# Second layer, stored-weight groups: the query-key product and the attention factors move from SBUF into the query PSUM bank

A Trainium2 kernel in raw Bass, reviewed for correctness before it was run.

## The reference

~~~python
import numpy as np
import jax
import jax.numpy as jnp
def _softmax(x, axis=-1):
    return jax.nn.softmax(x, axis=axis)
def _gelu(x):
    return jax.nn.gelu(x, approximate=True)
def _silu(x):
    return jax.nn.silu(x)
def _sigmoid(x):
    return jax.nn.sigmoid(x)
def _layernorm(x, axis=-1, eps=1e-05):
    m = jnp.mean(x, axis=axis, keepdims=True)
    v = jnp.var(x, axis=axis, keepdims=True)
    return (x - m) / jnp.sqrt(v + eps)
def _scatter_add(tgt, idx, src, axis=0):
    return tgt.at[idx].add(src)
def _segment_sum(src, seg, n):
    return jax.ops.segment_sum(src, seg, n)
kernel_name = 'mk_gnn_resnorm_d2_gnn_r32_9cefbe'
def setup_inputs(seed: int=0):
    np.random.seed(seed)
    _w = jnp.asarray
    def _rec_inputs():
        import jax
        import jax.numpy as jnp
        _gk = jax.random.key(seed)
        x = -0.0003713 + 1 * jax.random.normal(jax.random.fold_in(_gk, 1), (3125, 128), jnp.float32)
        _s = jax.random.randint(jax.random.fold_in(_gk, 2), (50000,), 0, 3125, jnp.int32)
        _d = jax.random.randint(jax.random.fold_in(_gk, 3), (50000,), 0, 3125, jnp.int32)
        _loop = jnp.arange(3125, dtype=jnp.int32)
        src = jnp.concatenate([_s, _d, _loop])
        dst = jnp.concatenate([_d, _s, _loop])
        _o = jnp.argsort(dst, stable=True)
        src = src[_o]
        dst = dst[_o]
        edge_attr_32 = 0.000189758 + 1.00013 * jax.random.normal(jax.random.fold_in(_gk, 12), (103125, 32), jnp.float32)
        edge_attr_64 = -8.16379e-05 + 0.999858 * jax.random.normal(jax.random.fold_in(_gk, 13), (103125, 64), jnp.float32)
        edge_weight = jax.random.uniform(jax.random.fold_in(_gk, 15), (103125,), jnp.float32, 0.0, 1)
        return (x, src, dst, edge_attr_32, edge_attr_64, edge_weight)
    x, src, dst, edge_attr_32, edge_attr_64, edge_weight = _rec_inputs()
    def _L0_gnn_setup():
        import jax, jax.numpy as jnp
        import numpy as np
        N_NODES = 3125
        N_EDGES = 50000
        D_IN = 128
        D_OUT = 128
        key = jax.random.key(seed)
        k1, k2, k3 = jax.random.split(key, 3)
        x = jax.random.normal(k1, (N_NODES, D_IN), dtype=jnp.float32)
        edge_index = jax.random.randint(k2, (2, N_EDGES), 0, N_NODES, dtype=jnp.int64)
        limit = float(np.sqrt(6.0 / (D_IN + D_OUT)))
        weight = jax.random.uniform(k3, (D_IN, D_OUT), dtype=jnp.float32, minval=-limit, maxval=limit)
        bias = jnp.zeros((D_OUT,), dtype=jnp.float32)
        return {'x': x, 'edge_index': edge_index, 'weight': weight, 'bias': bias}
    _L0_gnn_all = _L0_gnn_setup()
    _L0_gnn_in = {k: v for k, v in _L0_gnn_all.items() if k in ('weight', 'bias')}
    del _L0_gnn_all
    def _L1_gnn_setup():
        import jax, jax.numpy as jnp
        import numpy as np
        N_NODES = 3125
        N_EDGES = 50000
        D = 128
        H = 8
        HD = D // H
        RAD_IN, SPH_IN, HID = (64, 32, 256)
        AVG_NUM_NEIGHBORS = 16.0
        def _mlp(x, w0, b0, w1, b1):
            return jax.nn.silu(x @ w0 + b0) @ w1 + b1
        key = jax.random.key(seed)
        ks = jax.random.split(key, 16)
        def glorot(k, shape):
            fan_in, fan_out = (shape[0], shape[1])
            s = jnp.sqrt(2.0 / (fan_in + fan_out))
            return jax.random.normal(k, shape, dtype=jnp.float32) * s
        return {'node_feats': jax.random.normal(ks[0], (N_NODES, D), dtype=jnp.float32), 'edge_feats': jax.random.normal(ks[1], (N_EDGES, RAD_IN), dtype=jnp.float32), 'chi_scalar': jax.random.normal(ks[2], (N_EDGES, SPH_IN), dtype=jnp.float32), 'cutoffs': jax.random.uniform(ks[3], (N_EDGES,), dtype=jnp.float32), 'senders': jax.random.randint(ks[4], (N_EDGES,), 0, N_NODES, dtype=jnp.int32), 'receivers': jax.random.randint(ks[5], (N_EDGES,), 0, N_NODES, dtype=jnp.int32), 'rad_w0': glorot(ks[6], (RAD_IN, HID)), 'rad_b0': jnp.zeros((HID,), jnp.float32), 'rad_w1': glorot(ks[7], (HID, D)), 'rad_b1': jnp.zeros((D,), jnp.float32), 'sph_w0': glorot(ks[8], (SPH_IN, HID)), 'sph_b0': jnp.zeros((HID,), jnp.float32), 'sph_w1': glorot(ks[9], (HID, D)), 'sph_b1': jnp.zeros((D,), jnp.float32), 'wq': glorot(ks[10], (D, D)), 'wk': glorot(ks[11], (D, D)), 'wv': glorot(ks[12], (D, D))}
    _L1_gnn_all = _L1_gnn_setup()
    _L1_gnn_in = {k: v for k, v in _L1_gnn_all.items() if k in ('rad_w0', 'rad_b0', 'rad_w1', 'rad_b1', 'sph_w0', 'sph_b0', 'sph_w1', 'sph_b1', 'wq', 'wk', 'wv')}
    del _L1_gnn_all
    return {'x': x, 'src': src, 'dst': dst, 'edge_attr_32': edge_attr_32, 'edge_attr_64': edge_attr_64, 'edge_weight': edge_weight, 'L0_gnn_weight': _L0_gnn_in['weight'], 'L0_gnn_bias': _L0_gnn_in['bias'], 'L1_gnn_rad_w0': _L1_gnn_in['rad_w0'], 'L1_gnn_rad_b0': _L1_gnn_in['rad_b0'], 'L1_gnn_rad_w1': _L1_gnn_in['rad_w1'], 'L1_gnn_rad_b1': _L1_gnn_in['rad_b1'], 'L1_gnn_sph_w0': _L1_gnn_in['sph_w0'], 'L1_gnn_sph_b0': _L1_gnn_in['sph_b0'], 'L1_gnn_sph_w1': _L1_gnn_in['sph_w1'], 'L1_gnn_sph_b1': _L1_gnn_in['sph_b1'], 'L1_gnn_wq': _L1_gnn_in['wq'], 'L1_gnn_wk': _L1_gnn_in['wk'], 'L1_gnn_wv': _L1_gnn_in['wv']}
def reference(x, src, dst, edge_attr_32, edge_attr_64, edge_weight, L0_gnn_weight, L0_gnn_bias, L1_gnn_rad_w0, L1_gnn_rad_b0, L1_gnn_rad_w1, L1_gnn_rad_b1, L1_gnn_sph_w0, L1_gnn_sph_b0, L1_gnn_sph_w1, L1_gnn_sph_b1, L1_gnn_wq, L1_gnn_wk, L1_gnn_wv):
    import jax
    import jax.numpy as jnp
    def _L0_gnn_ref(x, edge_index, weight, bias):
        import jax, jax.numpy as jnp
        import numpy as np
        N_NODES = 3125
        N_EDGES = 50000
        D_IN = 128
        D_OUT = 128
        num_nodes = x.shape[0]
        src = edge_index[0]
        dst = edge_index[1]
        deg = jax.ops.segment_sum(jnp.ones_like(src, dtype=x.dtype), src, num_segments=num_nodes)
        deg_safe = jnp.where(deg > 0, deg, jnp.ones_like(deg))
        deg_inv_sqrt = jnp.where(deg > 0, jax.lax.rsqrt(deg_safe), jnp.zeros_like(deg))
        norm = deg_inv_sqrt[src] * deg_inv_sqrt[dst]
        h = x @ weight
        msgs = norm[:, None] * h[src]
        out = jax.ops.segment_sum(msgs, dst, num_segments=num_nodes)
        return out + bias
    def _L1_gnn_ref(node_feats, edge_feats, chi_scalar, cutoffs, senders, receivers, rad_w0, rad_b0, rad_w1, rad_b1, sph_w0, sph_b0, sph_w1, sph_b1, wq, wk, wv):
        import jax, jax.numpy as jnp
        import numpy as np
        N_NODES = 3125
        N_EDGES = 50000
        D = 128
        H = 8
        HD = D // H
        RAD_IN, SPH_IN, HID = (64, 32, 256)
        AVG_NUM_NEIGHBORS = 16.0
        def _mlp(x, w0, b0, w1, b1):
            return jax.nn.silu(x @ w0 + b0) @ w1 + b1
        n_nodes = node_feats.shape[0]
        w_ij = _mlp(edge_feats, rad_w0, rad_b0, rad_w1, rad_b1)
        w_ij = w_ij + _mlp(chi_scalar, sph_w0, sph_b0, sph_w1, sph_b1)
        w_ij = w_ij.reshape(-1, H, HD)
        q = (node_feats @ wq).reshape(-1, H, HD)[receivers]
        k = (node_feats @ wk).reshape(-1, H, HD)[senders]
        alpha = (q * w_ij * k).sum(axis=-1) / jnp.sqrt(jnp.float32(HD))
        alpha = alpha * cutoffs[:, None]
        v = (node_feats @ wv).reshape(-1, H, HD)[senders]
        out = jax.ops.segment_sum(alpha[..., None] * v, receivers, num_segments=n_nodes) / AVG_NUM_NEIGHBORS
        return out.reshape(n_nodes, D)
    edge_index = jnp.stack([src, dst])
    x = _layernorm(x + _L0_gnn_ref(x, edge_index, L0_gnn_weight, L0_gnn_bias), axis=-1)
    x = _layernorm(x + _L1_gnn_ref(x, edge_attr_64, edge_attr_32, edge_weight, src, dst, L1_gnn_rad_w0, L1_gnn_rad_b0, L1_gnn_rad_w1, L1_gnn_rad_b1, L1_gnn_sph_w0, L1_gnn_sph_b0, L1_gnn_sph_w1, L1_gnn_sph_b1, L1_gnn_wq, L1_gnn_wk, L1_gnn_wv), axis=-1)
    return x
_drawn_inputs = setup_inputs
def setup_inputs(seed=0):
    import zlib
    import numpy as np
    out = dict(_drawn_inputs(seed))
    spreads = {'L0_gnn_bias': (0.0, 0.1),
     'L1_gnn_rad_b0': (0.0, 0.553),
     'L1_gnn_rad_b1': (0.0, 0.358),
     'L1_gnn_sph_b0': (0.0, 0.582),
     'L1_gnn_sph_b1': (0.0, 0.339)}
    factors = {}
    for name, (base, spread) in spreads.items():
        noise = np.random.default_rng([zlib.crc32(name.encode()), seed]).standard_normal(out[name].shape)
        drawn = base * np.exp(spread * noise) if base else spread * noise
        out[name] = jnp.asarray(drawn.astype(out[name].dtype))
    for name, factor in factors.items():
        out[name] = (out[name] * factor).astype(out[name].dtype)
    return out
~~~

## The kernel before

This version passed the check below.

Parts that the change does not touch are left out, as marked.

~~~python
from contextlib import ExitStack
import concourse.bass as bass
from concourse import mybir
P = 128
WIN = 42
PARTS = 3
DIGITS = 64
TILES = 4
GE = P * TILES
HEADS, HD = 8, 16
RAD, SPH, HID = 64, 32, 256
EPS = 1e-5
AVG_NEIGHBORS = 16.0
UNROLL = 4
FIRST, LAST = 3, 2
UNROLL1, LAST1 = 8, 8
UNROLL2, LAST2 = 4, 4
CHUNK = 4
LO = P
NARROW = 12
KEY0 = 128
WIDE = 112
SPANS = 3
SPAN_BATCHES = 12
CLOSE = 8
GATHERED = 7
HOTS = 6
# ... lines 28 to 32 left out
ALU = mybir.AluOpType
ACT = mybir.ActivationFunctionType
AX = mybir.AxisListType
# ... lines 36 to 83 left out
def at(eng, value):
    return value if isinstance(value, int) else eng.snap(value)
def ds(start, size):
    return bass.DynSlice(start, size)
def build(nc, x, x_pad, src_idx, src_e, dst_e, dst_row, dst_first, cut_e, rad_t, sph_t, w_l0, b_l0, rad_w0, rad_b0,
          rad_w1, rad_b1, sph_w0, sph_b0, sph_w1, sph_b1, wq, wk, wv, out):
    N, D = x.shape
    NB = x_pad.shape[1]
    NP = NB * P
    G = dst_row.shape[0]
    COLS = G * TILES
    WINDOWS1, WINDOWS2 = -(-NP // NARROW), -(-NP // WIN)
    QROWS = PARTS * WIN
    PAIRS = G // 2
    UNITS = (PAIRS + 1) // 2
    COLS1 = UNITS * GATHERED + 1
    DENSE = COLS - COLS1
    COUNTED = DENSE // 2
    assert DENSE % 2 == 0 and COUNTED == 9 * (UNITS - 1) // 2
    KEYS = NB * NARROW
    LEN = 2 * SPAN_BATCHES
    PRODUCTS = -(-COUNTED // (SPANS * SPAN_BATCHES))
    assert UNROLL1 == CLOSE and 2 * SPANS * SPAN_BATCHES == 9 * CLOSE and PRODUCTS == (UNITS - 2) // CLOSE + 1
    MLPS2 = G - UNITS
    DEG_COLS = 18
    DEG_STEPS = -(-COLS // DEG_COLS)
    assert (DEG_STEPS - FIRST - LAST) % UNROLL == 0
    CHUNKS = -(-NB // CHUNK)
    XS_DVE = 0, NB * 3 // 10, NB * 6 // 10
    XS_ACT = NB * 6 // 10, NB * 8 // 10, NB
    HI = NP // DIGITS
    with ExitStack() as ctx:
        def sb(name, shape, dt=F32):
            return ctx.enter_context(nc.sbuf_tensor(name, shape, dt))
        def shared(name, shape, dt):
            with nc.sbuf_tensor(name, shape, dt) as tile:
                return tile
        def sem(name):
            return ctx.enter_context(nc.semaphore(name))
        def sems(name, k):
            return [sem(f"{name}{i}") for i in range(k)]
        relrow_d = nc.dram_tensor("relrow_d", (G, GE), BF16).ap()
        xs_d = nc.dram_tensor("xs_d", (NP, D), F32).ap()
        kv_d = nc.dram_tensor("kv_d", (NP, 2 * D), F32).ap()
        w_d = nc.dram_tensor("w_d", (PAIRS * P, TILES * D), F32).ap()
        q_d = nc.dram_tensor("q_d", (NP + WIN, PARTS, D), BF16).ap()
        acc = sb("acc", [P, NP + WIDE])
        nodes = sb("nodes", [P, NB, D])
        rounded = shared("rounded", [P, RING2 * TILES * 2 * D], F32R)
        arena = sb("arena", [P, RING2 * TILES * 2 * D])
        spare = shared("spare", [P, SPANS * NB * WIDE], F32)
        count = sb("count", [P, SPANS * NB * WIDE], F32R)
        xs_hi = shared("xs_hi", [P, NB, D], F32R)
        late = sb("late", [P, 3 * 2 * GE + GE + 64])
        idx = sb("idx", [P, 4, 2 * TILES], I32)
        onehot = sb("onehot", [P, 2, 2 * TILES + 2, WIN])
        qwin = sb("qwin", [P, 2, D], BF16)
        xraw = sb("xraw", [RAD, 3, 2, GE])
        xsplit = sb("xsplit", [P, 2, 2, GE], F32R)
        hid = sb("hid", [P, 2, 4, GE])
        w_sb = sb("w_sb", [P, 2, TILES * D])
        red = sb("red", [P, 2, TILES, HEADS])
        alpha = sb("alpha", [P, TILES, HEADS])
        rel0 = sb("rel0", [P, COLS])
        rel1 = sb("rel1", [P, COLS1])
        rel = sb("rel", [P, COLS])
        cut = sb("cut", [P, COLS])
        relrow0 = sb("relrow0", [PAIRS, 2, GE])
        relrow = sb("relrow", [PAIRS, 2, GE], BF16)
        base_f = sb("base_f", [P, PAIRS])
        base_i = sb("base_i", [1, PAIRS], I32)
        base1_f = sb("base1_f", [P, UNITS])
        base1_i = sb("base1_i", [1, UNITS], I32)
        off = sb("off", [P, 1])
        passes_i = sb("passes_i", [1, 2], I32)
        spread = sb("spread", [P, 8])
        tile_f = sb("tile_f", [P, DENSE])
        coff = sb("coff", [P, DENSE])
        coff_i = sb("coff_i", [1, DENSE // 2], I32)
        span_f = sb("span_f", [1, PRODUCTS * SPANS])
        span_i = sb("span_i", [1, PRODUCTS * SPANS], I32)
        near = sb("near", [P, DENSE])
        hi8 = sb("hi8", [P, DENSE])
        key = sb("key", [P, DENSE])
        low_f = sb("low_f", [P, DENSE])
        iota_key = sb("iota_key", [P, KEYS], BF16)
        low_hot = sb("low_hot", [P, 2 * HOTS, LO], BF16)
# ... lines 171 to 200 left out
        def part_i(tile, at, n):
            return tile[:, at:at + n].bitcast(I32), at + n
        prod, to = part(late, 0, 2 * TILES * D)
        prod = prod.rearrange("p (k f) -> p k f", k=2)
        msg, to = part(late, to, 2 * TILES * D)
        msg = msg.rearrange("p (k t f) -> p k t f", k=2, t=TILES)
        relrow_sb, to = part_bf(late, to, 4 * GE)
        relrow_sb = relrow_sb.rearrange("p (k e) -> p k e", k=4)
        onehot_t, to = part_bf(late, to, 2 * GE)
        onehot_t = onehot_t.rearrange("p (k e) -> p k e", k=2)
        dst_ei, to = part_i(late, 0, COLS)
        half_i, to = part_i(late, to, 2 * DENSE)
        half_i = half_i.rearrange("p (k e) -> p k e", k=2)
        tile_i, to = part_i(late, to, COLS)
        dst_rowi, to = part_i(late, to, 2 * GE)
        dst_rowi = dst_rowi[0:PAIRS, :].rearrange("p (k e) -> p k e", k=2)
        base_bi, to = part_i(late, to, PAIRS)
        gath1, to = part(arena, 0, 4 * TILES * D)
        gath1 = gath1.rearrange("p (k f) -> p k f", k=4)
        xs_sb, to = part(arena, to, NB * D)
        xs_sb = xs_sb.rearrange("p (b f) -> p b f", b=NB)
        check, to = part(arena, to, COLS + 2 * DENSE)
        src_i, to = part_i(arena, to, COLS)
        dig_i, _ = part_i(arena, 0, 2 * COLS)
        dig_i = dig_i.rearrange("p (k e) -> p k e", k=2)
        hi_hot, to = part_bf(arena, 0, 4 * HI * DEG_COLS)
        hi_hot = hi_hot.rearrange("p (k t a) -> p k t a", k=4, t=DEG_COLS)
        lo_hot, to = part_bf(arena, 4 * TILES * D, 4 * DIGITS * DEG_COLS)
        lo_hot = lo_hot.rearrange("p (k t a) -> p k t a", k=4, t=DEG_COLS)
        digits = hid[:, :, :, :].rearrange("p a b c -> p (a b c)")
        dig, to = part_bf(digits, 0, 4 * DEG_STEPS * DEG_COLS)
        dig = dig.rearrange("p (j c k) -> p j c k", j=2, k=2)
        gath2 = arena[:, :].rearrange("p (k f) -> p k f", k=RING2)
        counts = count[:, :].rearrange("p (k h w) -> p k h w", k=SPANS, h=NB)
        q_rest = prod
        q_parts, to = part_bf(spare, 0, 4 * 3 * CHUNK * D)
        xs_lo = rounded[:, 4 * TILES * D:4 * TILES * D + NB * D].rearrange("p (b f) -> p b f", b=NB)
        q_parts = q_parts.rearrange("p (k t f) -> p k t f", k=4, t=3)
        kv_out = arena[:, 0:4 * CHUNK * 2 * D].rearrange("p (c b f) -> p c b f", c=4, b=CHUNK)
        def blocks(c):
            return range(CHUNK * c, min(NB, CHUNK * (c + 1)))
        bank = [ctx.enter_context(nc.psum_tensor(f"bank{i}", [P, 512], F32)) for i in range(8)]
        hid1_ps, hid2_ps = bank[0:4], bank[0:3]
        w1_ps, w2_ps = bank[4:5], bank[3:5]
        count_ps = bank[5:7]
        sum1_ps = bank[7][:, 0:WIN]
        span_ps = bank[7][:, 3 * WIN:3 * WIN + SPANS * WIDE]
        q_ps = bank[5:7]
        sum2_ps = bank[7][:, 0:WIN]
        s_dst = sem("s_dst")
        s_dig = sem("s_dig")
        s_src = sem("s_src")
        s_wts = sem("s_wts")
        s_const = sem("s_const")
        s_part = sem("s_part")
        s_whi = sem("s_whi")
        s_cast = sem("s_cast")
        s_table = sem("s_table")
        s_split = sem("s_split")
        s_biased = sem("s_biased")
        s_pre = sem("s_pre")
        s_set = sem("s_set")
        s_viol = sem("s_viol")
        s_hot = sem("s_hot")
        s_degmm = sem("s_degmm")
        s_degp = sem("s_degp")
        s_xsa = sem("s_xsa")
        s_xs = sem("s_xs")
        s_bias = sem("s_bias")
        s_biasc = sem("s_biasc")
        s_pass1 = sem("s_pass1")
        s_fill = sem("s_fill")
        s_batch = sem("s_batch")
        s_count = sem("s_count")
# ... lines 275 to 319 left out
        s_q = sem("s_q")
        s_qk = sem("s_qk")
        s_qkw = sem("s_qkw")
        s_red = sem("s_red")
        s_al = sem("s_al")
        s_msg = sem("s_msg")
        s_sum2 = sem("s_sum2")
        s_acc2 = sem("s_acc2")
# ... lines 328 to 336 left out
        WEIGHTS = 16 * 19
# ... lines 338 to 346 left out
        def tiles1(s):
            return GATHERED + (1 if s.is_last() else 0)
        def gathered1(s, j):
            return (s.turn(2) + 1) * 16 * (TILES - j) + (16 if j and s.is_last() else 0)
        def batches(s):
            if s.is_last():
# ... lines 353 to 370 left out
        def _(sp):
# ... lines 372 to 382 left out
            for j, b in enumerate((rad_b0, sph_b0)):
                sp.dma_start(b0[:, 2 * j:2 * j + 2], b.rearrange("(c p) -> p c", p=P),
                              allow_slow_non_contiguous=True).then_inc(s_wts, 16)
            for j, w in enumerate((rad_w1, sph_w1)):
                sp.dma_start(w1[:, 2 * j:2 * j + 2, :], w.rearrange("(c p) f -> p c f", p=P)).then_inc(s_wts, 16)
# ... lines 388 to 410 left out
            def store_weights(s):
                row = at(sp, s.n * P)
                sp.wait_ge(s_wcopy, s.tick + 1)
                sp.dma_start(w_d[ds(row, P), :],
                             w_sb[:, s.slot(2), :]).then_inc(s_wstore[s.slot(2)], 16)
            def load_idx1(s):
                first, n = at(sp, s.n * GATHERED), tiles1(s)
# ... lines 418 to 469 left out
            def load_weights(s):
                row = at(sp, s.n * P)
                if not s.before(2):
                    sp.wait_ge(s_qkw, (s - 2).sub(4, 0, G).tick + 1)
                sp.dma_start(w_sb[:, s.slot(2), :], w_d[ds(row, P), :]).then_inc(s_wload[s.slot(2)], 16)
            def first_loads(p):
                sp.wait_ge(s_rows, p + 1)
# ... lines 477 to 525 left out
            def next_loads(p):
# ... lines 527 to 534 left out
                sp.dma_start(relrow_d.rearrange("(p j) e -> p j e", j=2), relrow[:, :, :]).then_inc(s_relrow, 16)
                sp.wait_ge(s_qkw, p * G + G)
                sp.sem_inc(s_sp_pass, 1)
                load_weights(s)
                sp.wait_ge(s_msg, p * G + G)
                sp.sem_inc(s_sp_pass, 1)
                for pair in pairs2(s) + pairs2(s + 1):
# ... lines 542 to 558 left out
            if N % P:
                sp.dma_start(out[N // P * P:N, :], nodes[0:N % P, N // P, :]).then_inc(s_out, 16)
            sp.wait_ge(s_out, 16 * (-(-(N // P) // CHUNK) + (1 if N % P else 0)))
        @block.gpsimd
        def _(pool):
            pool.iota(check[:, 0:KEYS], [[1, KEYS]], base=-KEY0, channel_multiplier=0,
                      allow_small_or_imprecise_dtypes=True).then_inc(s_const, 1)
            pool.wait_ge(s_const, 1)
            pool.tensor_copy(iota_key[:, :], check[:, 0:KEYS]).then_inc(s_const, 1)
            pool.memset(dig[:, :, COLS:DEG_STEPS * DEG_COLS, :], 255.0).then_inc(s_const, 1)
            pool.iota(iota_win[:, :], [[1, WIN]], base=0, channel_multiplier=0,
                      allow_small_or_imprecise_dtypes=True).then_inc(s_const, 1)
            pool.iota(iota_row[:, :, :], [[PARTS, WIN], [0, PARTS]], base=0, channel_multiplier=0,
                      allow_small_or_imprecise_dtypes=True).then_inc(s_const, 1)
            pool.memset(ones[:, :], 1.0).then_inc(s_const, 1)
            pool.memset(onehot[:, :, :, :], 0.0).then_inc(s_fill, 1)
# ... lines 575 to 649 left out
            def sweep2(s):
                for pair in pairs2(s):
                    pool.wait_ge(s_idx2[pair.slot(4)], pair.round(4) * 16 + 16)
                    for j in range(2):
                        group = pair.sub(2, j, G)
                        if not group.before(RING2):
                            pool.wait_ge(s_msg, (group - RING2).tick + 1)
                        gather(pair, j, s_idx2, s_gath2, gath2, kv_d, 2 * D)
            def start_over(s_gath, done, s_again):
# ... lines 659 to 678 left out
        def _(act):
# ... lines 680 to 750 left out
            def sweep1(s):
# ... lines 752 to 755 left out
                if not s.before(2):
                    act.wait_ge(s_wstore[s.slot(2)], ((s - 2).round(2) + 1) * 16)
                act.activation(w_sb[:, s.slot(2), :], w1_ps[0][:, :], ACT.Copy).then_inc(s_wcopy, 1)
                if not s.is_last():
                    act.wait_ge(s_wcopy, s.tick + 1)
# ... lines 761 to 784 left out
            def q_hi(c):
                cols = slice(0, len(blocks(c)) * D)
                act.wait_ge(s_projq, c + 1)
                if c >= 4:
                    act.wait_ge(s_qt[c % 4], 48 * (c // 4) + (48 if c % 4 == 1 else 0))
                act.activation(q_parts[:, c % 4, 0, cols], bank[4 + c % 2][:, cols], ACT.Copy).then_inc(s_hi, 1)
            def q_mid(c):
# ... lines 792 to 823 left out
            def sweep2(s):
                first = s.sub(4, 0, G)
                for j, m in enumerate(mlps2(s)):
                    activate(m, mlp2)
                    if not m.before(1) and not m.is_last():
                        group = first + (j or -1)
                        act.wait_ge(s_msg, group.tick + 1)
                        seed_bias(w2_ps[(m - 1).slot(2)][:, :], mlp2)
            n_pass2 = passes(act, 2)
# ... lines 833 to 842 left out
        def _(pe):
# ... lines 844 to 856 left out
            pe.wait_ge(s_const, 8)
            pe.matmul(bank[4][:, :], ones[0:2, :], b1_wide, start=True, stop=True).then_inc(s_bias, 1)
            pe.wait_ge(s_pre, PRE.viol)
            pe.matmul(bank[0][:, 0:1], ones[:, :], small[:, 2:3], start=True, stop=True).then_inc(s_viol, 1)
            pe.wait_ge(s_pre, PRE.passes)
            n_pass1, n_pass2 = passes(pe, 1), passes(pe, 2)
# ... lines 863 to 866 left out
            def layer1(s, mlp, chunks=range(4)):
# ... lines 868 to 871 left out
                for c in chunks:
# ... lines 873 to 875 left out
                    m, cols = c // 2, slice((c % 2) * P, (c % 2) * P + P)
                    mm = pe.matmul(to, w0_hi[:, m, cols], xsplit[:, b, m, :], start=True, stop=(m == 1))
                    if m == 0:
                        mm = pe.matmul(to, w0_lo[:, m, cols], xsplit[:, b, m, :], start=False, stop=True)
                    mm.then_inc(mlp.s_l1, 1)
            def layer2(s, mlp, w_ps, chunks=range(4)):
                b = s.slot(2)
                seeded = 1 if mlp is mlp1 else 2
                if 0 in chunks:
                    if s.before(seeded):
                        pe.matmul(w_ps[:, :], ones[0:2, :], b1_wide, start=True, stop=False, skip_group_check=True)
                    else:
                        earlier = Step(s.c - seeded, s.unroll, s.i, s.p, s.total - seeded)
                        pe.wait_ge(mlp.s_seed, earlier.tick + 1)
                for c in chunks:
                    pe.wait_ge(mlp.s_silu, s.tick * 4 + c + 1)
                    for t in range(TILES):
                        mm = pe.matmul(w_ps[:, t * D:(t + 1) * D], hid[:, b, c, t * P:(t + 1) * P], w1[:, c, :],
                                       start=False, stop=(c == 3), skip_group_check=True)
                if 3 in chunks:
                    mm.then_inc(mlp.s_w, 1)
            def add_tile(rows, b, k, n):
                return pe.matmul(bank[7][:, 0:3 * WIN], rows, onehot[:, b, k:k + 3, :].rearrange("p t n -> p (t n)"),
                                 start=(k == 0), stop=(k == n - 1), skip_group_check=True)
            def sum1(s):
                b = s.slot(2)
# ... lines 902 to 922 left out
            def sum_spans(added):
                pe.wait_ge(s_add, added)
                for h in range(NB):
                    for xs in (xs_hi, xs_lo):
                        mm = pe.matmul(span_ps, xs[:, h, :], counts[:, :, h, :], start=(h == 0 and xs is xs_hi),
                                       stop=(h == NB - 1 and xs is xs_lo), skip_group_check=True)
                mm.then_inc(s_span, 1)
            def sweep1(s):
# ... lines 931 to 933 left out
                if s.is_last():
                    pe.wait_ge(s_acc1, s.tick)
                    sum_spans((s.p + 1) * COUNTED)
                else:
                    count_batch(own[0])
                    layer1(s + 1, mlp1)
# ... lines 940 to 956 left out
            def convolve(c):
                if c >= 2:
                    pe.wait_ge(s_row, blocks(c - 2)[-1] + 1)
                for b in blocks(c):
                    at = b % CHUNK * D
                    mm = pe.matmul(bank[c % 2][:, at:at + D], acc[:, b * P:(b + 1) * P], w_l0_sb[:, :],
                                   start=True, stop=True, skip_group_check=True)
                mm.then_inc(s_conv, 1)
            def transpose(c):
# ... lines 966 to 972 left out
            def project_kv(c):
                pe.wait_ge(s_trc, c + 1)
                for b in blocks(c):
                    if b >= 4 and b % 2 == 0:
                        pe.wait_ge(s_projc, b // 2 - 1)
                    to = b % 2 * 2 * D
                    pe.matmul(bank[6 + b // 2 % 2][:, to:to + 2 * D], acc[:, b * P:(b + 1) * P], wqkv[:, D:3 * D],
                              start=True, stop=True, skip_group_check=True).then_inc(s_proj, 1)
            def project_q(c):
                if c >= 2:
                    pe.wait_ge(s_rest, c - 1)
                for b in blocks(c):
                    at = b % CHUNK * P
                    mm = pe.matmul(bank[4 + c % 2][:, at:at + D], acc[:, b * P:(b + 1) * P], wqkv[:, 0:D],
                                   start=True, stop=True, skip_group_check=True)
                mm.then_inc(s_projq, 1)
            convolve(0)
            convolve(1)
            for c in range(CHUNKS):
                if c + 2 < CHUNKS:
                    convolve(c + 2)
                transpose(c)
                if c >= 1:
                    project_kv(c - 1)
            project_kv(CHUNKS - 1)
            for c in range(CHUNKS):
                project_q(c)
            pe.wait_ge(s_projc, (NB + 1) // 2)
            pe.wait_ge(s_rest, CHUNKS)
            def expand_q(g):
                pair, j = Step(g.c // 2, max(1, g.unroll // 2), g.i, g.p, PAIRS), g.slot(2)
                pe.wait_ge(s_hott, g.tick + 1)
                if j == 0:
                    pe.wait_ge(s_qw[pair.slot(2)], (pair.round(2) + 1) * 16)
                if not g.before(2):
                    pe.wait_ge(s_qk, (g - 2).tick + 1)
                for t in range(TILES):
                    to, edges = q_ps[j][:, t * D:(t + 1) * D], slice(t * P, (t + 1) * P)
                    mm = pe.matmul(to, onehot_t[0:QROWS, j, edges], qwin[0:QROWS, pair.slot(2), :], start=True, stop=True,
                                   skip_group_check=True)
                mm.then_inc(s_q, 1)
            def sum2(g, turn=None):
                pair, j = Step(g.c // 2, max(1, g.unroll // 2), g.i, g.p, PAIRS), g.slot(2)
                pe.wait_ge(s_msg, (turn or g).tick + 1)
                if j == 0 and not pair.before(1):
                    pe.wait_ge(s_acc2, pair.tick)
                for t in range(TILES):
                    mm = add_tile(msg[:, j, t, :], pair.slot(2), j * TILES + t, 2 * TILES)
                mm.then_inc(s_sum2, 1)
            def mlp_group(m, group):
                if not m.is_last():
                    layer1(m + 1, mlp2, range(3))
                w_ps = w2_ps[m.slot(2)]
                if not m.before(2):
                    pe.wait_ge(s_msg, (group - (2 if m.slot(3) == 2 else 3)).tick + 1)
                layer2(m, mlp2, w_ps, range(1))
                if not m.is_last():
                    layer1(m + 1, mlp2, range(3, 4))
                layer2(m, mlp2, w_ps, range(1, 4))
            def sweep2(s):
# ... lines 1033 to 1070 left out
        def _(dve):
# ... lines 1072 to 1116 left out
            v = pre(dve.scalar_tensor_tensor(out=dinv[:, :], in0=deg[:, :], scalar=0.5, in1=dinv[:, :],
                                             op0=ALU.is_gt, op1=ALU.mult))
            assert v == PRE.dinv, v
            dve.wait_ge(s_wts, WEIGHTS)
            pre_wait(v)
            for j in range(2):
                own = slice(XS_DVE[j], XS_DVE[j + 1])
                v = pre(dve.tensor_tensor(xs_sb[:, own, :], nodes[:, own, :],
                                          dinv[:, own].unsqueeze(2).to_broadcast([P, own.stop - own.start, D]),
                                          ALU.mult))
                assert v == PRE.xs + j, v
            dve.wait_ge(s_set, SET.rel)
            pre(dve.tensor_reduce(small[:, 0:1], check[:, 0:COLS + COLS1], AX.X, ALU.max, apply_absolute_value=True))
            dve.wait_ge(s_set, SET.near)
            pre(dve.tensor_reduce(small[:, 1:2], near[:, :], AX.X, ALU.max, apply_absolute_value=True))
            dve.wait_ge(s_set, SET.coff)
            v = pre(dve.tensor_reduce(small[:, 6:7], check[:, COLS + COLS1:2 * COLS], AX.X, ALU.max, apply_absolute_value=True))
            pre_wait(v)
            v = pre(dve.tensor_scalar(small[:, 0:1], small[:, 0:1], WIN / 2 - 0.25, None, ALU.is_gt))
# ... lines 1136 to 1177 left out
            def start_pass1(p):
# ... lines 1179 to 1183 left out
                dve.wait_ge(s_pass1, p * PASS1 + 4)
                dve.tensor_scalar(check[:, own], rel[:, own], small[:, 5:6], 1024.0, ALU.is_ge, ALU.mult).then_inc(s_pass1, 1)
                dve.tensor_scalar(check[:, COLS:COLS + DENSE], key[:, :], float(NARROW - KEY0), 1024.0, ALU.is_ge, ALU.mult).then_inc(s_pass1, 1)
                dve.tensor_scalar(check[:, COLS + DENSE:COLS + 2 * DENSE], key[:, :], float(-KEY0), -1024.0, ALU.is_lt,
                                  ALU.mult).then_inc(s_pass1, 1)
                dve.tensor_scalar(off[:, :], off[:, :], float(NARROW), None, ALU.add).then_inc(s_pass1, 1)
                dve.tensor_tensor(key[:, :], key[:, :], hi8[:, :], ALU.add).then_inc(s_pass1, 1)
# ... lines 1191 to 1196 left out
            def next_rows():
                dve.tensor_scalar(relrow[:, :, :], relrow0[:, :, :], off[0:PAIRS, 0:1], float(PARTS),
                                  ALU.subtract, ALU.mult).then_inc(s_rows, 1)
            def start_pass2(p):
                dve.tensor_scalar(base_i[:, :], base_f[0:1, :], off[0:1, 0:1], None, ALU.add).then_inc(s_pass2, 1)
# ... lines 1202 to 1247 left out
            def sweep1(s):
# ... lines 1249 to 1255 left out
                bases = load(base1_i, s.n, 1, NP - 1)
                offsets = load(coff_i, own[0].n, len(own), WIDE - NARROW) if own else None
                def batch(j):
                    if j < len(own):
                        add_counts(own[j], offsets[j])
                        more_hots(own[j])
                if product(s):
# ... lines 1263 to 1273 left out
                    batch(1)
                else:
                    batch(0)
                    batch(1)
# ... lines 1278 to 1303 left out
            v_off = pre(dve.memset(off[:, :], 0.0))
            v = pre(dve.tensor_scalar(base_f[:, :], base_f[:, :], small[:, 3:4], None, ALU.mult))
            v_rb = pre(dve.tensor_scalar(small[0:PAIRS, 4:5], relrow0[:, 0, 0:1], small[0:PAIRS, 3:4], None, ALU.mult))
            pre_wait(v)
            pre(dve.tensor_tensor(by_pair(rel0[:, :]), by_pair(dst_f[:, :]), pair_bcast(base_f[:, :]), ALU.subtract))
# ... lines 1309 to 1331 left out
            def layer0_row(b):
# ... lines 1333 to 1336 left out
                dve.scalar_tensor_tensor(out=nodes[:, b, :], in0=bank[b // CHUNK % 2][:, at:at + D],
                                         scalar=dinv[:, b:b + 1], in1=nodes[:, b, :],
                                         op0=ALU.mult, op1=ALU.add).then_inc(s_row, 1)
                return nodes[:, b, :]
            def scale_and_shift(c, s_std, s_inv, s_shift):
# ... lines 1342 to 1344 left out
                dve.scalar_tensor_tensor(out=shift[:, own], in0=meanvar[:, own, 0], scalar=-1.0, in1=rstd[:, own],
                                         op0=ALU.mult, op1=ALU.mult).then_inc(s_shift, 1)
            def rest_of_q(c):
                cols = slice(0, len(blocks(c)) * D)
# ... lines 1349 to 1361 left out
            scale_and_shift(0, s_std, s_inv, s_shift)
            for c in range(CHUNKS + 1):
                if c + 1 < CHUNKS:
                    scale_and_shift(c + 1, s_std, s_inv, s_shift)
                if c + 2 < CHUNKS:
                    statistics(c + 2, layer0_row, s_row, lambda b: b + 1, s_bn, s_mv)
                    variance(c + 2, s_mv, s_var)
            for c in range(CHUNKS + 1):
                if c < CHUNKS:
                    rest_of_q(c)
                if c >= 1:
                    low_of_q(c - 1)
            def pair_of(g):
                return Step(g.c // 2, max(1, g.unroll // 2), g.i, g.p, PAIRS)
            def kv(g):
                return gath2[:, g.slot(RING2), :].rearrange("p (t c f) -> p t c f", t=TILES, c=2)
            def one_hot_t(g):
                pair, j = pair_of(g), g.slot(2)
                if j == 0:
                    dve.wait_ge(s_rr[pair.slot(2)], (pair.round(2) + 1) * 16)
                if not g.before(2):
                    dve.wait_ge(s_q, (g - 2).tick + 1)
                dve.tensor_scalar(onehot_t[0:QROWS, j, :], relrow_sb[0:QROWS, 2 * pair.slot(2) + j, :], iota_part[0:QROWS, :], None,
                                  ALU.is_equal).then_inc(s_hott, 1)
            def times_k(g):
                j = g.slot(2)
                dve.wait_ge(s_gath2[g.slot(RING2)], (g.turn(RING2) + 1) * 16 * TILES)
                dve.wait_ge(s_q, g.tick + 1)
                if not g.before(2):
                    dve.wait_ge(s_red, (g - 2).tick + 1)
                dve.tensor_tensor(prod[:, j, :].rearrange("p (t f) -> p t f", t=TILES), kv(g)[:, :, 0, :],
                                  q_ps[j][:, :].rearrange("p (t f) -> p t f", t=TILES), ALU.mult).then_inc(s_qk, 1)
            def times_w(g, s=None, m=None):
                j = g.slot(2)
                dve.wait_ge(s_qk, g.tick + 1)
                if m is None:
                    dve.wait_ge(s_wload[s.slot(2)], (s.round(2) + 1) * 16)
                    w = w_sb[:, s.slot(2), :]
                else:
                    dve.wait_ge(mlp2.s_w, m.tick + 1)
                    w = w2_ps[m.slot(2)][:, :]
                dve.tensor_tensor(prod[:, j, :], prod[:, j, :], w, ALU.mult).then_inc(s_qkw, 1)
            def head_sums(g, turn=None):
                j = g.slot(2)
                dve.wait_ge(s_qkw, (turn or g).tick + 1)
                dve.tensor_reduce(red[:, j, :, :].rearrange("p t h -> p (t h)"),
                                  prod[:, j, :].rearrange("p (h d) -> p h d", d=HD), AX.X, ALU.add).then_inc(s_red, 1)
            def factors(m):
                if m is None:
                    return alpha[:, :, :]
                return w2_ps[m.slot(2)][:, 0:TILES * HEADS].rearrange("p (t h) -> p t h", t=TILES)
            def times_cutoff(g, m=None, turn=None):
                j = g.slot(2)
                weight = cut[:, ds(g.n * TILES, TILES)].unsqueeze(2).to_broadcast([P, TILES, HEADS])
                dve.wait_ge(s_red, (turn or g).tick + 1)
                dve.tensor_tensor(factors(m), red[:, j, :, :], weight, ALU.mult).then_inc(s_al, 1)
            def message(g, m=None, turn=None):
                j = g.slot(2)
                a = factors(m).unsqueeze(3).to_broadcast([P, TILES, HEADS, HD])
                dve.wait_ge(s_al, (turn or g).tick + 1)
                if not g.before(2):
                    dve.wait_ge(s_sum2, (g - 2).tick + 1)
                dve.tensor_tensor(msg[:, j, :, :].rearrange("p t (h d) -> p t h d", d=HD),
                                  kv(g)[:, :, 1, :].rearrange("p t (h d) -> p t h d", d=HD), a,
                                  ALU.mult).then_inc(s_msg, 1)
            def add_pair(pair, base):
                if not pair.before(1):
                    dve.wait_ge(s_acc2, pair.tick)
                add_window(base, WIN, sum2_ps, s_sum2, pair.tick * 2 + 2, s_acc2, pair.tick)
            def last_step2(s):
                g, m, pairs = s.sub(4, 0, G), mlps2(s), pairs2(s)
                bases = load(base_i, s.n * 2 - 1, 2, NP - 1)
                times_w(g, s=s)
                head_sums(g, turn=g - 1)
                times_cutoff(g, turn=g - 1)
                message(g, turn=g - 1)
                dve.wait_ge(s_relrow, s.p * 16 + 16)
                next_rows()
                times_w(g - 1, m=m[0] - 1)
                head_sums(g - 1, turn=g)
                times_cutoff(g - 1, m[0] - 1, turn=g)
                message(g - 1, m[0] - 1, turn=g)
                times_k(g + 1)
                times_w(g + 1, m=m[0])
                head_sums(g + 1)
                times_cutoff(g + 1, m[0])
                message(g + 1, m[0])
                add_pair(pairs[0] - 1, bases[0])
                add_pair(pairs[0], bases[1])
            def sweep2(s):
                g, m, pairs = s.sub(4, 0, G), mlps2(s), pairs2(s)
                if s.is_last():
                    last_step2(s)
                    return
                if s.before(1):
                    split_lo(m[0], mlp2)
                    one_hot(pairs[0])
                    one_hot_t(g)
                    one_hot_t(g + 1)
                    times_k(g)
                    split_lo(m[1], mlp2)
                    one_hot_t(g + 2)
                    bases = load(base_i, 0, 1, NP - 1)
                else:
                    bases = load(base_i, s.n * 2 - 1, 2, NP - 1)
                    times_w(g - 1, m=m[0] - 1)
                times_w(g, s=s)
                if not s.before(1):
                    head_sums(g - 1)
                split_lo(m[2], mlp2)
                if not s.before(1):
                    times_cutoff(g - 1, m[0] - 1)
                times_k(g + 1)
                if not s.before(1):
                    message(g - 1, m[0] - 1)
                head_sums(g)
                one_hot_t(g + 3)
                times_cutoff(g)
                message(g)
                times_w(g + 1, m=m[0])
                times_k(g + 2)
                head_sums(g + 1)
                if not s.before(1):
                    add_pair(pairs[0] - 1, bases[0])
                times_cutoff(g + 1, m[0])
                one_hot(pairs[1])
                message(g + 1, m[0])
                split_lo(m[2] + 1, mlp2)
                one_hot_t(g + 4)
                times_w(g + 2, m=m[1])
                times_k(g + 3)
                head_sums(g + 2)
                add_pair(pairs[0], bases[-1])
                times_cutoff(g + 2, m[1])
                one_hot_t(g + 5)
                message(g + 2, m[1])
                if not s.is_last(2):
                    split_lo(m[2] + 2, mlp2)
                    one_hot_t(g + 6)
                one_hot(pairs[1] + 1)
                times_k(g + 4)
            n_pass2 = passes(dve, 2)
            dve.wait_ge(s_trc, CHUNKS)
            dve.wait_ge(s_part, 16)
            with dve.Fori(0, n_pass2) as p:
                start_pass2(p)
                steps2(dve, sweep2, p)
                dve.wait_ge(s_acc2, p * PAIRS + PAIRS)
                dve.wait_ge(s_again[1], p + 1)
            def layer1_row(b):
                return bank[b // CHUNK][:, b % CHUNK * P:(b % CHUNK + 1) * P]
            for c in range(CHUNKS):
                statistics(c, layer1_row, s_ftr, lambda b: b // CHUNK + 1, s_fbn, s_fmv)
                variance(c, s_fmv, s_fvar)
                if c >= 1:
                    scale_and_shift(c - 1, s_fstd, s_finv, s_fshift)
            scale_and_shift(CHUNKS - 1, s_fstd, s_finv, s_fshift)
PASS1 = 12
PASS2 = 3
class PRE:
    digits = 1
    deg = 9
    dinv = 11
    xs = 12
    viol = 19
# ... lines 1527 to 1544 left out
def kernel(**inputs):
# ... lines 1546 to 1571 left out
    for m in ("rad", "sph"):
        for w in ("w0", "b0", "w1", "b1"):
            arrays[f"{m}_{w}"] = a[f"L1_gnn_{m}_{w}"]
    nc = bacc.Bacc("TRN2", target_bir_lowering=False, num_devices=1)
    args = {k: nc.dram_tensor(f"in_{k}", v.shape, mybir.dt.from_np(v.dtype), kind="ExternalInput").ap()
            for k, v in arrays.items()}
    args["out"] = nc.dram_tensor("out_0", a["x"].shape, F32, kind="ExternalOutput").ap()
# ... lines 1579 to 1582 left out
~~~

## The change

One group in four takes its edge weights from `w_sb` instead of from a fresh MLP result in PSUM. For that group the change leaves the product of queries and keys in `q_ps[0]`, multiplies it by `w_sb` into `prod`, and then reuses the first 32 columns of the same bank for the per-head factors. The SBUF tile `alpha` goes away, and the VectorE instructions of that group have a PSUM operand in place of an SBUF one. The bank now stays in use until the group's message is formed, so `expand_q` two groups later waits on `s_msg` instead of `s_qk`.

~~~diff
--- before.py
+++ after.py
@@ -142,9 +142,8 @@
         xsplit = sb("xsplit", [P, 2, 2, GE], F32R)
         hid = sb("hid", [P, 2, 4, GE])
         w_sb = sb("w_sb", [P, 2, TILES * D])
         red = sb("red", [P, 2, TILES, HEADS])
-        alpha = sb("alpha", [P, TILES, HEADS])
         rel0 = sb("rel0", [P, COLS])
         rel1 = sb("rel1", [P, COLS1])
         rel = sb("rel", [P, COLS])
         cut = sb("cut", [P, COLS])
@@ -246,8 +245,9 @@
         sum1_ps = bank[7][:, 0:WIN]
         span_ps = bank[7][:, 3 * WIN:3 * WIN + SPANS * WIDE]
         q_ps = bank[5:7]
         sum2_ps = bank[7][:, 0:WIN]
+        alpha_ps = q_ps[0][:, 0:TILES * HEADS].rearrange("p (t h) -> p t h", t=TILES)
         s_dst = sem("s_dst")
         s_dig = sem("s_dig")
         s_src = sem("s_src")
         s_wts = sem("s_wts")
@@ -1004,9 +1004,9 @@
                 pe.wait_ge(s_hott, g.tick + 1)
                 if j == 0:
                     pe.wait_ge(s_qw[pair.slot(2)], (pair.round(2) + 1) * 16)
                 if not g.before(2):
-                    pe.wait_ge(s_qk, (g - 2).tick + 1)
+                    pe.wait_ge(s_msg if g.slot(4) == 2 else s_qk, (g - 2).tick + 1)
                 for t in range(TILES):
                     to, edges = q_ps[j][:, t * D:(t + 1) * D], slice(t * P, (t + 1) * P)
                     mm = pe.matmul(to, onehot_t[0:QROWS, j, edges], qwin[0:QROWS, pair.slot(2), :], start=True, stop=True,
                                    skip_group_check=True)
@@ -1382,34 +1382,34 @@
                 if not g.before(2):
                     dve.wait_ge(s_q, (g - 2).tick + 1)
                 dve.tensor_scalar(onehot_t[0:QROWS, j, :], relrow_sb[0:QROWS, 2 * pair.slot(2) + j, :], iota_part[0:QROWS, :], None,
                                   ALU.is_equal).then_inc(s_hott, 1)
-            def times_k(g):
+            def times_k(g, stored=False):
                 j = g.slot(2)
                 dve.wait_ge(s_gath2[g.slot(RING2)], (g.turn(RING2) + 1) * 16 * TILES)
                 dve.wait_ge(s_q, g.tick + 1)
                 if not g.before(2):
                     dve.wait_ge(s_red, (g - 2).tick + 1)
-                dve.tensor_tensor(prod[:, j, :].rearrange("p (t f) -> p t f", t=TILES), kv(g)[:, :, 0, :],
-                                  q_ps[j][:, :].rearrange("p (t f) -> p t f", t=TILES), ALU.mult).then_inc(s_qk, 1)
+                queries = q_ps[j][:, :].rearrange("p (t f) -> p t f", t=TILES)
+                to = queries if stored else prod[:, j, :].rearrange("p (t f) -> p t f", t=TILES)
+                dve.tensor_tensor(to, kv(g)[:, :, 0, :], queries, ALU.mult).then_inc(s_qk, 1)
             def times_w(g, s=None, m=None):
                 j = g.slot(2)
                 dve.wait_ge(s_qk, g.tick + 1)
                 if m is None:
                     dve.wait_ge(s_wload[s.slot(2)], (s.round(2) + 1) * 16)
-                    w = w_sb[:, s.slot(2), :]
+                    dve.tensor_tensor(prod[:, j, :], q_ps[j][:, :], w_sb[:, s.slot(2), :], ALU.mult).then_inc(s_qkw, 1)
                 else:
                     dve.wait_ge(mlp2.s_w, m.tick + 1)
-                    w = w2_ps[m.slot(2)][:, :]
-                dve.tensor_tensor(prod[:, j, :], prod[:, j, :], w, ALU.mult).then_inc(s_qkw, 1)
+                    dve.tensor_tensor(prod[:, j, :], prod[:, j, :], w2_ps[m.slot(2)][:, :], ALU.mult).then_inc(s_qkw, 1)
             def head_sums(g, turn=None):
                 j = g.slot(2)
                 dve.wait_ge(s_qkw, (turn or g).tick + 1)
                 dve.tensor_reduce(red[:, j, :, :].rearrange("p t h -> p (t h)"),
                                   prod[:, j, :].rearrange("p (h d) -> p h d", d=HD), AX.X, ALU.add).then_inc(s_red, 1)
             def factors(m):
                 if m is None:
-                    return alpha[:, :, :]
+                    return alpha_ps
                 return w2_ps[m.slot(2)][:, 0:TILES * HEADS].rearrange("p (t h) -> p t h", t=TILES)
             def times_cutoff(g, m=None, turn=None):
                 j = g.slot(2)
                 weight = cut[:, ds(g.n * TILES, TILES)].unsqueeze(2).to_broadcast([P, TILES, HEADS])
@@ -1457,9 +1457,9 @@
                     split_lo(m[0], mlp2)
                     one_hot(pairs[0])
                     one_hot_t(g)
                     one_hot_t(g + 1)
-                    times_k(g)
+                    times_k(g, stored=True)
                     split_lo(m[1], mlp2)
                     one_hot_t(g + 2)
                     bases = load(base_i, 0, 1, NP - 1)
                 else:
@@ -1498,9 +1498,9 @@
                 if not s.is_last(2):
                     split_lo(m[2] + 2, mlp2)
                     one_hot_t(g + 6)
                 one_hot(pairs[1] + 1)
-                times_k(g + 4)
+                times_k(g + 4, stored=True)
             n_pass2 = passes(dve, 2)
             dve.wait_ge(s_trc, CHUNKS)
             dve.wait_ge(s_part, 16)
             with dve.Fori(0, n_pass2) as p:
~~~

## The check

The check is the build for the chip, then a run in the instruction-level simulator with its race detector on. The run must end, and the outputs must be finite and agree with the reference within bounds. The ways it can end:

A. it passes
B. a data race: two accesses to the same memory (SBUF, PSUM or DRAM) that nothing orders, a PSUM bank conflict among them
C. a semaphore race: a wait that different increments can meet, or an increment or clear that is not ordered with a wait and can change what the wait sees
D. deadlock or hang: instructions wait on each other for ever, whether the build finds the cycle, the simulator stops, or the run times out
E. NaN or inf turns up in an output or on the way
F. wrong values: finite, but they differ from the reference by more than the check allows
G. a read of memory that was never written or still holds another tile's data, or an access out of bounds
H. the build refuses the kernel: no space, an operand or instruction that the hardware rules do not allow, or a check of the builder such as low-precision accumulation
I. the chip stops the program with an error

## The review, before the run

**Which groups change.** With 103125 edges and GE = 512, G = 202, PAIRS = 101 and UNITS = 51, which satisfies `COUNTED == 9 * (UNITS - 1) // 2` (225). Stored groups are g = 4s. `times_w(g, s=s)` now reads `q_ps[j]`, so every such group needs `times_k(..., stored=True)`. Group 0 gets it in the `s.before(1)` branch. Groups 4 to 200 get it from `times_k(g + 4, stored=True)` in steps 0 to 49. `last_step2` calls only `times_k(g + 1)`, an MLP group, which correctly stays in `prod`.

**Bank 5, the main risk.** Group 4s has slot 0, so `q_ps[0]` is the bank that both `q_ps[j]` and `alpha_ps` mean.
- PE writes it, and `times_k` waits on `s_q`.
- `times_w` waits on `s_qk`, and `head_sums` on `s_qkw`.
- `times_cutoff` waits on `s_red` before overwriting columns 0 to 31, so `times_w` has finished reading them.
- `message` waits on `s_al`.

The next PE writer is `expand_q(4s+2)`, where `g.slot(4) == 2` selects `s_msg` at `(g - 2).tick + 1`. Messages are issued in group order in every ordinary step, so that count means message(4s) is complete, and the chain above covers every earlier access. `expand_q(4s+4)` still waits on `s_qk` of 4s+2, whose product goes to `prod`. Bank 6 is unchanged.

**Swapped order in the last step.** `message(g, turn=g - 1)` runs before message(g-1) for g = 200, so a count there names a different group. The new wait would need group 202, which does not exist. The turn-adjusted waits on `s_qkw`, `s_red` and `s_al` still order 200's read, overwrite and use of bank 5.

**Next pass and final transposes.** A new pass skips the wait through `before(2)`. However, its first `expand_q` needs `s_hott`, which VectorE raises only after `dve.wait_ge(s_acc2, p * PAIRS + PAIRS)`, and that lies behind `sum2(200)` and its `s_msg` wait. PE has itself waited for message(200) in that sum.

**`prod` reuse.** `times_w` is now the first writer of `prod[:, 0, :]` for group 4s. It carries no `s_red` wait of its own. It waits on `s_qk` of the same group, and the `times_k` that raises it waited on `s_red` of g-2, so head_sums(g-2) has finished. The earlier alias `q_rest = prod` is also done, because `s_q` depends on the stored query parts.

**Operand rules.** The Trainium skill's PSUM page allows a VectorE instruction one tensor input from PSUM. `times_k` has `kv` in SBUF, `times_w` has `w_sb` in SBUF and `message` has `kv` in SBUF, so each has exactly one. All PSUM writes are fp32. The in-place product uses identical input and output patterns. `expand_q` uses `start=True` on all four column ranges, so old bank contents cannot be accumulated.

**Layout and numerics.** `q_ps`, `prod` and `w_sb` are all `(t f)` over 512 columns, and `alpha_ps` has the shape the old tile had. The multiplications and their order are unchanged.

**Deadlock, the place of least trust.** `expand_q(g+2)` used to need only times_k(g), issued at the end of the previous step. It now needs message(g).
- VectorE reaches message(g) before `times_k(g + 2)`, so there is no cycle on that engine.
- Before message(g), VectorE needs `expand_q(g+1)`, the previous step's third MLP, layer 1 of `m[0]` (for `split_lo(m[2])`) and `sum2(g-2)`.
- It does not need layer 2 of `m[0]`, because `times_w(g + 1, m=m[0])` comes after message(g).

PE must therefore issue those four before `expand_q(g+2)`. The body of PE's `sweep2` is not shown. message(g-2) precedes times_k(g) on VectorE, so `sum2(g-2)` was ready earlier than `expand_q(g+2)` even under the old wait, and the natural order is safe. If that sum stood after the expansion, PE and VectorE would block each other for ever.

**Build.** `alpha` appears in the shown code only in `factors`. Removing it frees 128 bytes per partition and keeps alignment.

Chances: A 72%, B 5%, C 1%, D 15%, E 1%, F 2%, G 1%, H 2%, I 1%.

Forecast: A

## The result

The version passed the check. It also gave the right result on a Trainium2 chip.

## An earlier try

An earlier version of this change failed with a data race:

~~~text
PsumBankConflict: PSUM bank conflict (core 0): DVE WRITE(bank7) and the earlier PE WRITE(bank7) both use PSUM bank 7, partitions 0-31, and nothing orders them: the earlier instruction is PE instruction #3333 and engine DVE is only synchronized with PE instructions through #3299. Two engines may not access one 2048-byte PSUM bank within the same 32-partition quadrant at the same time, reads included and whether or not their bytes overlap (here partitions 0-127 on PE and 0-127 on DVE): the bank is one single-ported RAM per partition and the hardware does not arbitrate. On trn2 the NEFF runs to completion and NRT reports TRAINIUM_NC_ERROR_TYPE_PSUM_COLLISION (NRT_EXEC_COMPLETED_WITH_ERR, code 1004), a colliding read can return corrupted data and a colliding Activation or DVE write is mostly dropped; measured for every pairing of a PE write, an Activation read or write and a DVE read or write in one block, clean across quadrants and across banks. Order the two with a semaphore wait, or put them on different banks. (neuron-cc's scheduler fences such pairs, in a pass concourse does not run; Tile serializes the accesses to each PSUM bank.)
[cut]
~~~

From that version to this one:

~~~diff
--- before.py
+++ after.py
@@ -240,19 +240,19 @@
             return range(CHUNK * c, min(NB, CHUNK * (c + 1)))
         bank = [ctx.enter_context(nc.psum_tensor(f"bank{i}", [P, 512], F32)) for i in range(8)]
         hid1_ps, hid2_ps = bank[0:4], bank[0:3]
         w1_ps, w2_ps = bank[4:5], bank[3:5]
         count_ps = bank[5:7]
         sum1_ps = bank[7][:, 0:WIN]
         span_ps = bank[7][:, 3 * WIN:3 * WIN + SPANS * WIDE]
         q_ps = bank[5:7]
         sum2_ps = bank[7][:, 0:WIN]
-        alpha_ps = bank[7][:, 4 * WIN:4 * WIN + TILES * HEADS].rearrange("p (t h) -> p t h", t=TILES)
+        alpha_ps = q_ps[0][:, 0:TILES * HEADS].rearrange("p (t h) -> p t h", t=TILES)
         s_dst = sem("s_dst")
         s_dig = sem("s_dig")
         s_src = sem("s_src")
         s_wts = sem("s_wts")
         s_const = sem("s_const")
         s_part = sem("s_part")
         s_whi = sem("s_whi")
         s_cast = sem("s_cast")
         s_table = sem("s_table")
@@ -999,19 +999,19 @@
                 project_q(c)
             pe.wait_ge(s_projc, (NB + 1) // 2)
             pe.wait_ge(s_rest, CHUNKS)
             def expand_q(g):
                 pair, j = Step(g.c // 2, max(1, g.unroll // 2), g.i, g.p, PAIRS), g.slot(2)
                 pe.wait_ge(s_hott, g.tick + 1)
                 if j == 0:
                     pe.wait_ge(s_qw[pair.slot(2)], (pair.round(2) + 1) * 16)
                 if not g.before(2):
-                    pe.wait_ge(s_qkw if g.slot(4) == 2 else s_qk, (g - 2).tick + 1)
+                    pe.wait_ge(s_msg if g.slot(4) == 2 else s_qk, (g - 2).tick + 1)
                 for t in range(TILES):
                     to, edges = q_ps[j][:, t * D:(t + 1) * D], slice(t * P, (t + 1) * P)
                     mm = pe.matmul(to, onehot_t[0:QROWS, j, edges], qwin[0:QROWS, pair.slot(2), :], start=True, stop=True,
                                    skip_group_check=True)
                 mm.then_inc(s_q, 1)
             def sum2(g, turn=None):
                 pair, j = Step(g.c // 2, max(1, g.unroll // 2), g.i, g.p, PAIRS), g.slot(2)
                 pe.wait_ge(s_msg, (turn or g).tick + 1)
                 if j == 0 and not pair.before(1):
~~~

## Which parts matter

Each of these was run through the same check:

- the change without its part at lines 146 to 146 (from `alpha = sb("alpha", [P, TILES, HEADS])`) of the kernel before: passed the check
- the change without its part at lines 1392 to 1403 (from `dve.tensor_tensor(prod[:, j, :].rearrange("p (t f) -> p t f", t=TILES)`) of the kernel before: passed the check

## Why

**The factors' new home.** The earlier try decides this point. It put `alpha_ps` in `bank[7]`, columns 168 to 199, and failed with `DVE WRITE(bank7)` against `the earlier PE WRITE(bank7)`. The PE write is most plausibly the second layer's `add_tile`, which writes columns 0 to 125 of that bank; if so, no byte was shared. The tool counts the bank and quadrant.

The VectorE write there is most plausibly `times_cutoff` of a stored group, the only shown new write to that bank. It waits on `s_red` alone. In an ordinary step `message(g - 1, ...)` has just released `sum2(g-1)`, and nothing between it and `times_cutoff(g)` waits for that sum.

**Why bank 5 is safe.** Each access to `q_ps[0]` for group g = 4s waits, directly or through `head_sums` (which reads `prod`), for the one before:
- `times_k` waits on `s_q`;
- `times_w` waits on `s_qk`;
- `head_sums` waits on `s_qkw`;
- `times_cutoff` waits on `s_red` before it overwrites columns 0 to 31;
- `message` waits on `s_al`.

The next PE writer is `expand_q(g+2)`, which has slot 2 of 4 and takes `pe.wait_ge(s_msg if g.slot(4) == 2 else s_qk, (g - 2).tick + 1)`. Ordinary steps issue messages in the order g-1, g, g+1, g+2, so this count includes message(g).

The earlier try waited on `s_qkw` here, which covers the product's last read but not the factors. With factors in bank 5, that wait would not by itself order PE's matmuls after `times_cutoff` and `message`; whether the order of PE's `sweep2`, which is not shown, would do so is not known (not run).

**Writers and readers of the product agree.** `times_w(g, s=s)` always reads `q_ps`. Group 0 is stored by the first-step branch, and groups 4 to 200 by `times_k(g + 4, stored=True)` in steps 0 to 49. A missing `stored=True` would multiply bare queries by weights and give finite wrong values (not run).

**`prod`.** `times_w` is now the first writer of `prod[:, 0, :]` for a stored group. Its `s_qk` wait reaches back through `times_k`, which waited on `s_red` of g-2, so the old reader has finished.

**Last step.** Group 200 comes before 199. The `turn=g - 1` arguments make the `s_qkw`, `s_red` and `s_al` waits count group 200's own increments. No group 202 exists to need the new `s_msg` wait.

**Progress.** On VectorE, `message(g)` precedes `times_k(g + 2)`, the consumer of `expand_q(g+2)`. The completed run shows that PE's order also allows this.

**Parts left out.** Keeping the unused `alpha` tile passes, so its removal does not matter to the result. Keeping the product in `prod`, with the factors still in bank 5, passes too. The factor move therefore passes the check without the product move.

**Not settled.** No run isolates the new wait. The runs do not say how many passes were executed, so the reuse of bank 5 across passes rests on reading. No timing is shown.

## On a chip

This version also gave the right result on a Trainium2 chip, so that question is answered for the run made. A correct result does not prove every ordering under other timing; for bank 5 that rests on the semaphore chain in the code. The Trainium skill's PSUM page says colliding accesses are not arbitrated and can corrupt data.

## The review in hindsight

The forecast was right. The deciding step was following bank 5 through all its VectorE accesses and matching them to the new wait: "so that count means message(4s) is complete, and the chain above covers every earlier access." Listing which groups get `stored=True`, from 0 to 200, closed the risk that a stored group reads bare queries. The turn-adjusted counts closed the swapped last step.

The place of least trust was the longer wait in `expand_q`. The review named the four PE tasks that had to come first and argued from the old wait that `sum2(g-2)` was already ready earlier. Its 15% on a deadlock was tied to the unseen order, and the run ended normally.

The heading "Next pass and final transposes" promises more than the paragraph spells out. `layer1_row` shows that the closing statistics also read bank 5, which PE code that is not shown must fill, and only the last sentence, about PE's wait in `sum2(200)`, reaches that fill. That argument is sound if PE issues it after that sum.

## What to carry to other kernels

When a temporary moves from SBUF into PSUM, order it against every access by another engine to its bank and quadrant: free columns beside an accumulator are not free space, as the bank 7 try showed. A bank already handed back and forth by semaphores can be a better host; check that the next writer's wait covers the temporary's last reader, that the temporary's writer waits for the last read of what it overwrites, and that the longer wait closes no cycle between the engines. Where a shared helper starts reading from the new place for some trips, list those trips and check that each producer call writes there.
